# A change to a kernel

A Trainium2 kernel in raw Bass. Each change is traced through the code before it is run; then its result is given, and at the end why.

## The inputs

From the reference program:

~~~python
kernel_name = 'mk_hybrid_d2_jaxref_r8_bd36d2'
~~~

The reference program's inputs, by name, type and shape:

~~~text
L0_attn_a_hidden_states: float32 [16, 256, 128]
L0_attn_a_Wq: float32 [1024, 128]
L0_attn_a_bq: float32 [1024]
L0_attn_a_Wk: float32 [1024, 128]
L0_attn_a_bk: float32 [1024]
L0_attn_a_Wv: float32 [1024, 128]
L0_attn_a_bv: float32 [1024]
L0_attn_a_Wo: float32 [128, 1024]
L0_attn_a_bo: float32 [128]
L0_attn_b_w_qkv: float32 [128, 384]
L0_attn_b_w_out: float32 [128, 128]
L0_ffn_w_gate: int32 [384, 128]
L0_ffn_w_up: int32 [384, 128]
L0_ffn_w_down: int32 [128, 384]
L1_attn_a_w_attn: float32 [384, 128]
L1_attn_a_w_proj: float32 [128, 128]
L1_attn_b_Wq: float32 [128, 128]
L1_attn_b_bq: float32 [128]
L1_attn_b_Wk: float32 [128, 128]
L1_attn_b_bk: float32 [128]
L1_attn_b_Wv: float32 [128, 128]
L1_attn_b_bv: float32 [128]
L1_attn_b_Wo: float32 [128, 128]
L1_attn_b_bo: float32 [128]
L1_attn_b_U: float32 [8, 8]
L1_attn_b_V: float32 [8, 8]
L1_ffn_w_gate: float32 [352, 128]
L1_ffn_w_up: float32 [352, 128]
L1_ffn_w_down: float32 [128, 352]
~~~

## The kernel

This version passes the check below. Parts that the changes do not touch are left out, as marked.

~~~python
from contextlib import ExitStack
import concourse.bass as bass
import numpy as np
from concourse import mybir
F32 = mybir.dt.float32
F32R = mybir.dt.float32r
BF16 = mybir.dt.bfloat16
I32 = mybir.dt.int32
ACT = mybir.ActivationFunctionType
ALU = mybir.AluOpType
AX = mybir.AxisListType
P = 128
SEQS, TOK, DIM = 16, 256, 128
TILES = TOK // P
BATCH = SEQS
RING = 2
FIRST = 2
HEADS = 16
BIG_D = 64
BIG = HEADS * BIG_D
CHUNKS = BIG // P
SD = DIM // HEADS
CHUNK = 64
# ... lines 24 to 27 left out
HID0, HID1 = 384, 352
H0C = HID0 // P
H1C = [P, P, HID1 - 2 * P]
# ... lines 31 to 37 left out
AHEAD = {"band": None, "causal": "ffn0", "chunk": "ffn0", "lowrank": "ffn1", "end": "ffn1"}
ATTENTIONS = ("band", "causal", "chunk", "lowrank")
SMALL = ("causal", "chunk", "lowrank")
CONSTANT = ("band", "lowrank")
UNITS = [(kind, b) for kind in (*ATTENTIONS, "end") for b in range(BATCH)]
SCORE_FILLS = {"band": 6, "causal": 6, "chunk": 2, "lowrank": 8}
# ... lines 44 to 49 stand in the diff
def forward_steps(kind):
    return norm_steps(AHEAD[kind]) + [("ffn", 1), ("hid", 1), ("ffn", 2), ("hid", 2)]
def finish_steps(kind):
    steps = [*(("quant", i) for i in range(len(QUANT_OPS))), ("ffn", 3)] if AHEAD[kind] == "ffn1" else []
    return steps + [("down",), ("res",)]
# ... lines 55 to 81 left out
def work(kind, step):
    name, i = step[0], step[-1] if len(step) > 1 else 0
    big, low, fp4 = kind == "band", kind == "lowrank", AHEAD[kind] == "ffn1"
    first = step[-1] == 0
    narrow = name == "S" and kind in ("band", "causal") and not first
    return {
# ... lines 88 to 97 left out
        "down": [("pe", 1.34)],
        "res": [("dve", 0.34), ("sp", 0.5)] if kind == "end" else [("dve", 1.35), ("pool", 0.85)],
        "qk": [("pe", 1.43), ("dve", 1.56), ("pool", 1.21)] if big else [("pe", 0.72 if low else 1.43)],
# ... lines 101 to 106 stand in the diff
        "score": [("pe", {"band": 0.78, "causal": 0.56 if i > 1 else 0.77, "chunk": 0.3, "lowrank": 0.24}.get(kind)), ("dve", 1.13)],
        "parts": [("pool", 1.0)],
        "nm": [("pe", 0.12), ("act", 0.28)],
        "S": [("pe", {"band": 0.99 if narrow else 1.74, "causal": 0.55 if narrow else 0.8, "chunk": 0.52, "lowrank": 0.48}.get(kind)),
# ... lines 111 to 118 left out
        "out": [("pe", 3.7 if big else 0.5), ("dve", 1.35), ("pool", 0.85)],
    }[name]
def needs(u, step, eng):
# ... lines 122 to 127 stand in the diff
            yield u, ("low", True), "dve"
        if step == ("ffn", 3):
            yield u, ("quant", 2), "pool"
        if name == "down":
            yield (u, ("ffn", 3), "act") if AHEAD[kind] == "ffn1" else (u, ("hid", 2), "dve")
# ... lines 133 to 235 left out
    if eng == "sp" and name == "stack":
        yield u, ("cast", 1), "pool"
        if u == BATCH:
            yield u, ("zero",), "pool"
        if u >= BATCH + RING:
            yield u - RING, LAST_S[UNITS[u - RING][0]], "pe"
# ... lines 242 to 248 stand in the diff
WAKE = {"pe": 0.05, "act": 0.03, "dve": 0.03, "pool": 0.07, "sp": 0.1}
LEAD = {
    "pe": {
        "tail": {"band": -1.574, "causal": 26.104, "chunk": 10.753, "lowrank": -0.884},
        "finish": {"causal": -2.336, "chunk": -0.206, "lowrank": -0.262, "end": -0.693},
# ... lines 254 to 281 left out
def released_by(u, step):
    name, small = step[0], UNITS[u][0] != "band"
# ... lines 284 to 290 left out
def queued():
    stages = {stage: [] for stage in STAGES}
    for u, (kind, _) in enumerate(UNITS):
        if kind != "band":
            stages["forward"] += [(u, step) for step in forward_steps(kind)]
            stages["finish"] += [(u, step) for step in finish_steps(kind)]
# ... lines 297 to 302 stand in the diff
    for stage, steps in stages.items():
        for u, step in steps:
            before_this = None
            for eng, time in work(UNITS[u][0], step):
                waits = [*needs(u, step, eng)] + [before_this] * (before_this is not None)
                queues[stage, eng].append((u, step, time, waits))
                before_this = (u, step, eng)
    earlier = {(u, step, eng): waits + [(*q[i - 1][:2], eng)] * (i > 0)
               for (_, eng), q in queues.items() for i, (u, step, _, waits) in enumerate(q)}
# ... lines 312 to 325 left out
def make_plan():
# ... lines 327 to 329 left out
    order, slots = {eng: [] for eng in ENGINES}, {}
    held = [[] for _ in range(SLOTS)]
    left = sum(len(q) for q in queues.values())
    while left:
        known = [(done[of[-1]] if of else 0.0, s) for s, of in enumerate(held) if not of or of[-1] in done]
        slot_at, slot = min(known) if known else (None, None)
# ... lines 336 to 358 left out
        (stage, eng), (u, step, time, _) = key, queues[key][heads[key]]
# ... lines 360 to 369 left out
ORDER, SLOT, MODEL_END = make_plan()
# ... lines 371 to 377 left out
FRONT_NO = numbered("pe", "front", lambda u, step: step[0] in FRONT_FILLS)
# ... lines 379 to 386 left out
def build(nc, a, out):
    ctx = ExitStack()
    with ctx:
        def sb(name, shape, dt=F32):
            return ctx.enter_context(nc.sbuf_tensor(name, shape, dt))
# ... lines 392 to 394 left out
        def sem(name, kept=False):
            s = ctx.enter_context(nc.semaphore(name))
            if not kept:
                loop_sems.append(s)
            return s
        ident = sb("ident", [P, P])
# ... lines 401 to 409 left out
                "chunk": sb("rope_chunk", [P, 2, TOK])}
        bias_qk = sb("bias_qk", [P, CHUNKS, 4])
        band_qk = [sb(f"band_qk{i}", [P, CHUNKS, 4, P], F32R) for i in range(2)]
        band_v = [sb(f"band_v{i}", [P, BIG], F32R) for i in range(2)]
        band_o = sb("band_o", [P, CHUNKS, DIM])
        small_qkv = {n: [sb(f"{n}_qkv{i}", [P, 5, P], F32R) for i in range(2)] for n in SMALL}
        small_o = {n: sb(f"{n}_o", [P, DIM]) for n in SMALL}
        low_bias = sb("low_bias", [P, 3])
        const_row = [sb(f"const_row{i}", [1, DIM]) for i in range(2)]
        const = {n: sb(f"const_{n}", [P, DIM]) for n in CONSTANT}
        int_gu = sb("int_gu", [P, H0C, 2, P], F32R)
        int_d = sb("int_d", [P, H0C, DIM])
        fp4_gu = [sb(f"fp4_gu{i}", [P, 2, HID1], F32R) for i in range(2)]
        fp4_d = sb("fp4_d", [P, 3, DIM])
        x = sb("x", [P, BATCH, TILES, DIM])
        stats6 = sb("stats6", [P, TILES, 6])
# ... lines 426 to 431 stand in the diff
        band_r = sb("band_r", [P, RING, CHUNKS, 2, TOK])
        band_rb = sb("band_rb", [P, CHUNKS, 2, TOK], BF16)
        band_va = sb("band_va", [P, RING, TILES, HEADS, BIG_D])
        parts = sb("parts", [P, 3, 2, TOK], BF16)
# ... lines 436 to 450 left out
        small_d = sb("small_d", [P, 2, TOK])
        ctxT = sb("ctxT", [P, CHUNKS, TOK])
        va_flat = band_va[:, 0].rearrange("p t h d -> p (t h d)")
# ... lines 454 to 462 left out
        at = 2 * half_r + TILES * HID1
# ... lines 464 to 467 left out
        NW = 6 * P + HID1
        rb_flat = band_rb[:].rearrange("p j q n -> p (j q n)").bitcast(F32)
        xq = rb_flat[:, 2 * NQ + 2 * NQ // BLOCK:2 * NQ + 2 * NQ // BLOCK + TOK].rearrange("p (t c) -> p t c", t=TILES)
        def quant_buffers(flat, n):
# ... lines 472 to 484 stand in the diff
        rstd_ready = sem("rstd_ready")
        xn_ready = sem("xn_ready")
        const_added = sem("const_added")
        front_full = sem("front_full")
        back_full = sem("back_full")
        slot_free = [sem(f"slot_free{i}") for i in range(SLOTS)]
        xh_ready = sem("xh_ready")
# ... lines 492 to 497 stand in the diff
        rest1 = sem("rest1")
        cast2 = sem("cast2")
# ... lines 500 to 516 left out
        dve_link = sem("dve_link")
        loads = [sem(f"load{i}", kept=True) for i in range(len(a["loads"]))]
        set_act = sem("set_act", kept=True)
# ... lines 520 to 525 stand in the diff
            def by_block(v):
                return v.rearrange("p (b e) -> p b e", e=BLOCK)
            def spread(v):
                return v.unsqueeze(2).to_broadcast([P, blocks, BLOCK])
            ops = (
                lambda: v.tensor_reduce(amax, by_block(src), axis=AX.X, op=ALU.max, apply_absolute_value=True),
                lambda: v.tensor_scalar(amax, amax, 1.0 / 6.0, 1e-12 / keep, ALU.mult, ALU.max),
                lambda: v.reciprocal(rs, amax),
                lambda: v.tensor_tensor(by_block(qx), by_block(src), spread(rs), ALU.mult),
                lambda: v.tensor_scalar(qp.bitcast(I32), qx.bitcast(I32), 0x7F800000, None, ALU.bitwise_and),
                lambda: v.tensor_scalar(qp, qp, 1.0, 1.5 * 2.0 ** 22, ALU.max, ALU.mult),
                lambda at, blocks: v.tensor_tensor(qx[:, at], qx[:, at], qp[:, at], ALU.add),
                lambda at, blocks: v.tensor_tensor(qx[:, at], qx[:, at], qp[:, at], ALU.subtract),
                lambda at, blocks: v.tensor_tensor(by_block(dst[:, at]), by_block(qx[:, at]),
                                                   amax[:, blocks].unsqueeze(2).to_broadcast([P, blocks.stop - blocks.start, BLOCK]), ALU.mult))
            for i in which:
                if i < 6:
                    last = ops[i]()
                    link(last)
                    continue
                for k in range(pieces):
                    part = slice(k * blocks // pieces, (k + 1) * blocks // pieces)
                    last = ops[i](slice(part.start * BLOCK, part.stop * BLOCK), part)
                    if i < len(ops) - 1 or k < pieces - 1:
                        link(last)
            return last
        staged = [0]
# ... lines 553 to 565 stand in the diff
        st_intd = probs_i[:, H0C * 2 * P:H0C * 3 * P]
        st_lb, st_bv = ctxT[:, 0, 0:3], ctxT[:, 1, 0:CHUNKS]
        st_bo = ctxT[0:1, 2, :].rearrange("p (a b) -> p a b", a=2)
# ... lines 569 to 601 stand in the diff
                nc.gpsimd.memset(minus_half[:], -0.5)
# ... lines 603 to 608 stand in the diff
            def _(dve):
                linked = [0]
                def link(ins):
                    linked[0] += 1
                    ins.then_inc(dve_link, 1)
                    dve.wait_ge(dve_link, linked[0])
# ... lines 615 to 641 stand in the diff
                link(split(low, st_lowf))
                link(nc.vector.tensor_copy(small_o["lowrank"][:], slots[:, 0, 512:512 + P]))
                nc.vector.tensor_copy(low_bias[:], slots[:, 0, 704:707]).then_inc(set_dve, 1)
                loaded(dve, "bo")
                dve.wait_ge(set_pe, 2)
# ... lines 647 to 662 stand in the diff
                    return nc.tensor.matmul(o, lhsT, rhs, start=start, stop=stop)
                loaded(pe, "low", "diag", "low_bias", "ident", "band_o", "bv")
                for i, d in enumerate((0, 0, 1)):
                    mm(slots[:, 0, i * P:(i + 1) * P], st_low[:, i, :], st_diag[:, d, :])
                    mm(slots[:, 0, 704 + i:705 + i], st_diag[:, d, :], st_lb[:, i:i + 1])
# ... lines 668 to 685 stand in the diff
        first_sem, last_sem = loop_sems[0].num, loop_sems[-1].num
        assert last_sem - first_sem + 1 == len(loop_sems)
        def clear_semaphores():
# ... lines 689 to 699 left out
        qbase = [before(u, {kind: 1 for kind in AHEAD if AHEAD[kind] == "ffn1"}) for u in range(n_units + 1)]
        def last_exp(u):
            return BACK_NO[u, LAST_S[UNITS[u][0]]]
        def slot(u, step):
            return slots[:, SLOT[u, step][0], :]
        def free_sem(u, step):
            return slot_free[SLOT[u, step][0]]
        def released(eng, u, step):
            eng.wait_ge(slot_free[SLOT[u, step][0]], SLOT[u, step][1] + 1)
# ... lines 709 to 716 left out
            if kind == "lowrank":
                return i // 4, 4 * (i % 4), 4, TOK
            return (0, 8 * i, 8, P) if i < 2 else (1, 4 * (i - 2), 4, TOK)
# ... lines 720 to 727 stand in the diff
                        sp.wait_ge(x_final, b + 1)
                        sp.dma_start(out[b].rearrange("(t p) c -> p t c", p=P), x[:, b]).then_inc(stored, 16)
                    if step != ("stack",):
                        return
                    s = sbase[u]
                    sp.wait_ge(split_done, s + 1)
                    if s:
                        sp.wait_ge(stack_loaded, 64 * s)
                    for part, t, n in ((0, 0, 3), (1, 3, 2), (2, 5, 1)):
                        sp.dma_start(scratch[0, t:t + n].rearrange("t p n -> p t n"),
                                     parts[:, part:part + 1, 0, :].to_broadcast([P, n, TOK])).then_inc(scratch_written, 16)
                    for t, n in ((0, 3), (3, 2), (5, 1)):
                        sp.dma_start(scratch[1, t:t + n].rearrange("t p n -> p t n"),
                                     parts[:, 0:n, 1, :]).then_inc(scratch_written, 16)
                    sp.wait_ge(scratch_written, WRITES * (s + 1))
                    sp.wait_ge(back_full, last_exp(max(u - RING, BATCH - RING) if s < RING else u - RING) + 1)
                    sp.wait_ge(stack_zeroed, 1)
                    for qk in range(2):
                        rows = scratch[qk].rearrange("t (d h) n -> (t d) h n", h=HEADS)
                        for half in range(2):
                            sp.dma_start(stack[qk][64 * half:64 * half + KROWS, b % RING],
                                         rows[:, half::2, :]).then_inc(stack_loaded, 16)
                walk("sp", front_half, None)
                sp.wait_ge(stored, 16 * BATCH)
            @block.gpsimd
            def _(pool):
# ... lines 754 to 759 left out
                def link(ins):
                    linked[0] += 1
                    ins.then_inc(pool_link, 1)
                    pool.wait_ge(pool_link, linked[0])
                def norm(u, ahead):
                    b = UNITS[u][1]
                    xn = xn_ffn if ahead else xn_attn
                    if ahead and u == BATCH:
                        pool.wait_ge(pv_done, gbase[BATCH - RING + 1])
                    elif ahead and qbase[u]:
                        pool.wait_ge(xq_scaled, qbase[u])
                    elif u > BATCH * ahead:
                        pool.wait_ge(front_full, FRONT_NO[u - 1, ("xT", ahead)] + 1)
                    pool.wait_ge(rstd_ready, RSTD_NO[u, ahead] + 1)
                    for t in range(TILES):
                        nc.gpsimd.tensor_scalar(xn[:, t, :], x[:, b, t, :], mean_var[:, b, t, 0:1],
                                                rstd[:, b, t:t + 1], ALU.subtract, ALU.mult).then_inc(xn_ready, 1)
                def negated_maxima(u):
# ... lines 778 to 784 left out
                    src, rest = nmx[:, u % 2], nmx_d[:]
# ... lines 786 to 789 left out
                    nc.gpsimd.tensor_tensor(p3, twice(rest), p2, ALU.subtract).then_inc(nm_ready, 1)
                def clear_values():
                    pool.wait_ge(pv_done, gbase[BATCH])
                    link(nc.gpsimd.memset(small_va, 0.0))
                    nc.gpsimd.memset(small_va[:, :, :, :, SD:SD + 1].rearrange("p b t h d -> p (b t h) d"), 1.0).then_inc(values_clear, 1)
                def front_half(u, step):
# ... lines 796 to 802 left out
                    if step == ("rope",) and kind != "lowrank":
                        pool.wait_ge(rope_ready, 2 * (sbase[u] + 1))
                        nc.gpsimd.tensor_tensor(small_r, small_r, small_d[:], ALU.add).then_inc(rot_ready, 1)
# ... lines 806 to 811 left out
                    if step == ("zero",):
                        pool.wait_ge(back_full, last_exp(BATCH - RING) + 1)
                        nc.gpsimd.memset(band_flat[:, 0:2 * half_r], 0.0).then_inc(stack_zeroed, 1)
                    if step == ("xq", 1):
                        pool.wait_ge(xq_scaled, qbase[u] + 1)
# ... lines 817 to 826 left out
                    if kind == "band" and step[0] == "qk":
# ... lines 828 to 832 left out
                        part = rope_part[:, n % 2]
# ... lines 834 to 848 left out
            def _(act):
# ... lines 850 to 855 left out
                def ffn(u, i):
                    kind = AHEAD[UNITS[u][0]]
                    n, F = FRONT_NO[u, ("ffn", i)], slot(u, ("ffn", i))
# ... lines 859 to 867 left out
                    else:
                        act.wait_ge(front_full, n + 1)
                        F = F.rearrange("p (t c) -> p t c", t=TILES)
# ... lines 871 to 874 left out
                             F[0:H1C[2], :, 2 * P:3 * P]).then_inc(free_sem(u, ("ffn", i)), 1)
# ... lines 876 to 949 left out
            def _(dve):
                linked = [0]
                def link(ins):
                    linked[0] += 1
                    ins.then_inc(dve_link, 1)
                    dve.wait_ge(dve_link, linked[0])
# ... lines 956 to 968 left out
                def low_part(u, ahead):
                    hi, lo = xT_ffn if ahead else xT_attn
                    dve.wait_ge(xh_ready, LOW_NO[u, ahead] + 1)
                    nc.vector.tensor_tensor(lo[:], slot(u, ("xT", ahead))[:, 0:TOK], hi[:], ALU.subtract).then_inc(free_sem(u, ("xT", ahead)), 1)
                def ffn(u, i):
                    kind = AHEAD[UNITS[u][0]]
                    F = slot(u, ("ffn", i))
# ... lines 976 to 984 left out
                    if kind == "ffn0":
                        w = 2 if i == 1 else 1
                        F = F[:, 0:512 * w].rearrange("p (w g c) -> p w g c", w=w, g=2)
# ... lines 988 to 994 left out
                    nc.vector.tensor_tensor(h_out, g_out, up, ALU.mult).then_inc(free_sem(u, ("ffn", i)), 1)
                def quantise_hidden(u, i):
                    if i == 0:
                        released(dve, u, ("ffn", 1))
                        released(dve, u, ("ffn", 2))
                        if qbase[u]:
                            dve.wait_ge(hq_ready, qbase[u])
# ... lines 1002 to 1004 left out
                def down(u):
                    n, b = FRONT_NO[u, ("down",)], UNITS[u][1]
                    dve.wait_ge(front_full, n + 1)
                    xb = x[:, b].rearrange("p t c -> p (t c)")
                    scale = 0.5 / 127.0 ** 3 if AHEAD[UNITS[u][0]] == "ffn0" else 0.5
                    nc.vector.scalar_tensor_tensor(xb, slot(u, ("down",))[:, 0:TOK], scale, xb, ALU.mult, ALU.add).then_inc(free_sem(u, ("down",)), 1)
# ... lines 1011 to 1017 left out
                def maxima(u, step):
# ... lines 1019 to 1021 left out
                    dve.wait_ge(front_full, FRONT_NO[u, step] + 1)
                    src = slot(u, step).rearrange("p (a j w) -> p a j w", a=2, w=width)
                    dst = nmx[:, u % 2, t, h:h + heads].rearrange("p (j a) -> p a j", a=2)
                    nc.vector.tensor_reduce(dst, src, axis=AX.X, op=ALU.max, negate=True).then_inc(free_sem(u, step), 1)
                def three_parts(out3, src, rest, done):
# ... lines 1027 to 1032 left out
                    nc.vector.tensor_tensor(p3, twice(rest), p2, ALU.subtract).then_inc(done, 1)
                def front_half(u, step):
# ... lines 1035 to 1044 left out
                    if name == "st":
                        if b == 0:
                            dve.wait_ge(x0_loaded, 16 * FIRST)
                        if b == FIRST:
                            dve.wait_ge(x_loaded, 16 * (BATCH - FIRST))
# ... lines 1050 to 1052 left out
                    if kind == "band" and name == "qk":
# ... lines 1054 to 1057 left out
                        dve.wait_ge(front_full, n + 1)
# ... lines 1059 to 1066 left out
                        dve.sem_inc(free_sem(u, step), 1)
                    if name == "rope":
                        n = FRONT_NO[u, ("qk", 0)]
                        dve.wait_ge(front_full, n + 1)
                        if sbase[u]:
                            dve.wait_ge(split_done, sbase[u])
                        F = slot(u, ("qk", 0)).rearrange("p (qk rot c) -> p rot qk c", qk=2, rot=2)
                        if kind == "lowrank":
                            link(nc.vector.tensor_scalar(small_r[:, 0], F[:, 0, 0], low_bias[:, 0:1], None, ALU.add))
                            link(nc.vector.tensor_scalar(small_r[:, 1], F[:, 0, 1], low_bias[:, 1:2], None, ALU.add))
                            dve.sem_inc(free_sem(u, ("qk", 0)), 1)
                            dve.sem_inc(rot_ready, 1)
                        else:
                            for i, products in enumerate((small_r, small_d[:])):
                                nc.vector.tensor_tensor(products, F[:, i], twice(rope[kind][:, i]), ALU.mult).then_inc(rope_ready, 1)
                            dve.wait_ge(rope_ready, 2 * (sbase[u] + 1))
# ... lines 1083 to 1088 stand in the diff
                    if name == "den":
                        n = BACK_NO[u, step]
                        dve.wait_ge(back_full, n + 1)
                        den = slot(u, step)[:, 0:TOK].rearrange("p (t j r) -> p t j r", t=TILES, j=4)[:, :, :, 0:GROUPS]
                        nc.vector.reciprocal(rden[:].rearrange("p t (g j) -> p t j g", g=GROUPS), den).then_inc(free_sem(u, step), 1)
                        released(dve, u, step)
                        three_parts(rd3, rden[:], nmx_r[:], rden_ready)
                    if name == "scale":
                        n, g = BACK_NO[u, step], step[1]
                        dve.wait_ge(back_full, n + 1)
                        part = ctxT[:, 2 * g:2 * g + 2, :]
                        nc.vector.tensor_tensor(part, slot(u, step).rearrange("p (c n) -> p c n", c=2)[:, :, 0:TOK], part, ALU.mult).then_inc(free_sem(u, step), 1)
                    if name == "ctx":
# ... lines 1102 to 1105 left out
                        nc.vector.tensor_tensor(ctxn[:, t, :].rearrange("p (h d) -> p h d", d=SD), view[:, :, 0:SD],
                                                rden[:, t, :].unsqueeze(2).to_broadcast([P, HEADS, SD]), ALU.mult).then_inc(free_sem(u, step), 1)
                    if name == "out":
# ... lines 1109 to 1113 left out
                        nc.vector.tensor_tensor(xb, slot(u, step)[:, 0:TOK], xb, ALU.add).then_inc(free_sem(u, step), 1)
# ... lines 1115 to 1118 left out
            def _(pe):
                def mm(o, lhsT, rhs, start=True, stop=True, shared=False):
                    return nc.tensor.matmul(o, lhsT, rhs, start=start, stop=stop, skip_group_check=shared)
# ... lines 1122 to 1129 left out
                def take(u, step):
                    at, filled = SLOT[u, step]
                    if filled:
                        pe.wait_ge(slot_free[at], filled)
                    return slots[:, at, :]
# ... lines 1135 to 1140 left out
                def transposed_norm(u, ahead):
                    F = take(u, ("xT", ahead))
                    if ahead and AHEAD[UNITS[u][0]] == "ffn1":
                        pe.wait_ge(xq_ready, qbase[u] + 1)
                    else:
                        pe.wait_ge(xn_ready, 2 * (XN_NO[u, ahead] + 1))
                    src = xq if ahead and AHEAD[UNITS[u][0]] == "ffn1" else xn_ffn if ahead else xn_attn
                    for t in range(TILES):
                        last = nc.tensor.transpose(F[:, t * P:(t + 1) * P], src[:, t, :], ident[:])
                    last.then_inc(front_full, 1)
                def ffn(u, i):
                    kind = AHEAD[UNITS[u][0]]
                    if i < 3:
                        F = take(u, ("ffn", i))
                        released(pe, u, ("xT", True))
                        if kind == "ffn0":
                            for j in ((0, 1) if i == 1 else (2,)):
                                for g in range(2):
                                    o = F[:, (j % 2) * 512 + g * TOK:(j % 2) * 512 + (g + 1) * TOK]
# ... lines 1160 to 1165 stand in the diff
                    else:
                        F = take(u, ("ffn", 3))
                        pe.wait_ge(hq_ready, qbase[u] + 1)
# ... lines 1169 to 1171 left out
                        last.then_inc(front_full, 1)
                def down(u):
                    kind = AHEAD[UNITS[u][0]]
                    F = take(u, ("down",))
# ... lines 1176 to 1183 left out
                    for t in range(TILES):
                        for j, n in enumerate(rows):
                            last = mm(F[:, t * P:(t + 1) * P], hid[0:n, j, t * P:(t + 1) * P], w[0:n, j, :], j == 0, j == 2)
                    last.then_inc(front_full, 1)
                def front_half(u, step):
                    kind, b = UNITS[u]
# ... lines 1190 to 1195 stand in the diff
                        transposed_norm(u, step[1])
                    if name == "score":
                        row_scores(u, step)
                    if name in ("qk", "v"):
                        F = take(u, step)
# ... lines 1201 to 1214 left out
                        last.then_inc(front_full, 1)
                def row_scores(u, step):
                    kind, b = UNITS[u]
                    F = take(u, step)
                    t, h0, heads, width = score_part(kind, step[1])
                    if kind == "band":
                        pe.wait_ge(band_cast, (b + 1) * CHUNKS)
# ... lines 1222 to 1227 left out
                    for h in range(h0, h0 + heads):
                        at = (h - h0) // 2 * width
# ... lines 1230 to 1236 left out
                        if kind == "chunk":
                            for c in range(2):
                                at = slice(t * P + c * CHUNK, t * P + (c + 1) * CHUNK)
# ... lines 1240 to 1242 left out
                    last.then_inc(front_full, 1)
                def scores(u, step):
# ... lines 1245 to 1248 left out
                    F = take(u, step)
# ... lines 1250 to 1261 left out
                    for pair in zip(heads[0::2], heads[1::2]):
                        at = (pair[0] - heads[0]) // 2 * width
# ... lines 1264 to 1278 left out
                def values(u, g):
# ... lines 1280 to 1303 left out
                    if kind == "band":
                        for cc in range(2):
                            for kt in range(2):
                                for tile in range(2):
                                    i = 2 * cc + tile
                                    p, at = probs_of(i, kt)
                                    o = ctx_ps[64 * tile:64 * tile + 64, 0, cc * TOK:(cc + 1) * TOK]
                                    mm(o[:, at], band_va[:, b % RING, kt, 4 * g + i, :], p, kt == 0, kt == 1)
                        for kt in range(2):
                            for i in range(4):
                                p, at = probs_of(i, kt)
                                last = mm(ctx_ps[32 * i:32 * i + 32, 1, at], one_col[:, GROUPS - 1 - g:GROUPS - 1 - g + 32], p, g == 0 and kt == 0, True, shared=True)
                    else:
                        for kt in range(2):
                            for i in range(4):
                                p, at = probs_of(i, kt)
# ... lines 1320 to 1327 left out
                def back_half(u, step):
# ... lines 1329 to 1369 left out
                    if name == "out":
# ... lines 1371 to 1373 left out
                        for t in range(TILES):
                            o = B[:, t * P:(t + 1) * P]
                            for j in range(chunks):
                                w = band_o[:, j, :] if kind == "band" else small_o[kind][:]
                                src = ctxT[:, j if kind == "band" else 4, t * P:(t + 1) * P]
# ... lines 1379 to 1387 left out
def _layout(inputs):
# ... lines 1389 to 1414 left out
    qk = w4.transpose(3, 1, 0, 2).reshape(P, 2, CHUNKS * 2 * P)
# ... lines 1416 to 1424 left out
    small = []
# ... lines 1426 to 1432 left out
    diag = np.zeros((3, P, P), np.float32)
# ... lines 1434 to 1436 left out
        diag[1, s, s] = v["L1_attn_b_V"]
        diag[2, s, s] = v["L1_attn_b_U"]
    d["diag"] = diag.transpose(1, 0, 2)
    d["low_bias"] = np.stack([v["L1_attn_b_bq"], v["L1_attn_b_bk"], v["L1_attn_b_bv"]], 1)
    gu = np.stack([v["L0_ffn_w_gate"], v["L0_ffn_w_up"]]).reshape(2, H0C, P, DIM)
    d["int_gu"] = gu.transpose(3, 1, 0, 2).reshape(P, H0C * 2 * P)
# ... lines 1443 to 1451 stand in the diff
    arrays = _layout(inputs)
    nc = bacc.Bacc("TRN2", target_bir_lowering=False, num_devices=1)
    a = {"loads": _LOADS}
# ... lines 1455 to 1460 left out
~~~

## The check

Each version is built for the chip and then run in the instruction-level simulator with its race detector on. The run must end, and the outputs must be finite and agree with the reference within bounds. A version can fail by a data race, a semaphore race, a deadlock, NaN or inf, wrong values, a read of memory that it has not written, or a refusal by the build. The simulator fills memory that was never written with NaN and refuses most reads of bytes that still belong to an earlier tile. The race detector takes semaphore waits and drains, with what follows from them, as order. Queue order serves between TensorE's matmuls and transposes, except in the row-tile case below; on another engine it does not order a compute instruction's write after an earlier compute instruction's read, whatever the distance. It also counts as data races, when nothing orders them, two engines on one PSUM bank and 32-partition quadrant, reads included; two matmuls from different row tiles of one tiling mode into one bank and quadrant; and two Pool instructions in which different Q7 cores both read or both write the same 16 partitions, the cores being counted from each operand's start partition. A wait on an engine's compute instruction covers its earlier compute instructions. Most reads of SBUF or PSUM bytes last written under another tensor's name are refused, padding included.

## Change 1, to the kernel above

~~~diff
--- before.py
+++ after.py
@@ -44,6 +44,7 @@
 EXP_FILLS = {"band": 2, "causal": 2, "chunk": 1, "lowrank": 2}
 EXP_GROUPS = {"band": 4, "causal": 4, "chunk": 2, "lowrank": 4}
 SLOTS = 3
+WEIGHTS_AT = 5
 def norm_steps(ahead):
     quantised = [("xq", i) for i in range(len(XQ_OPS))] if ahead == "ffn1" else []
     return [("xn", bool(ahead)), *quantised, ("xT", bool(ahead)), ("low", bool(ahead))]
@@ -101,6 +102,8 @@
         "rope": [("dve", 0.8)] if low else [("dve", 1.3), ("pool", 1.25)],
         "cast": [("act", 0.52)] if big else [("act", 0.52), ("pool", 1.1)],
         "clear": [("pool", 3.0)],
+        "fp4q": [("dve", 4.3)],
+        "fp4t": [("pe", 0.4), ("dve", 0.8 if i == 2 else 1.15)],
         "zero": [("pool", 4.5)],
         "stack": [("sp", 7.6)],
         "v": [("pe", 1.4), ("act", 0.92)] if big else [("pe", 0.67), ("act", 0.28)],
@@ -122,6 +125,8 @@
     kind, name = UNITS[u][0], step[0]
     same = u and AHEAD[UNITS[u - 1][0]] == AHEAD[kind]
     if eng == "pe":
+        if name == "fp4t":
+            yield u, ("fp4q", step[1]), "dve"
         if name == "xT":
             yield u, ("xq", 1) if step[1] and AHEAD[kind] == "ffn1" else ("xn", step[1]), "pool"
         if name == "ffn" and step[1] < 3:
@@ -242,7 +247,7 @@
 LAST_S = {kind: ("S", EXP_GROUPS[kind] - 1, n - 1) for kind, n in EXP_FILLS.items()}
 LAST_V = {kind: ("V", n - 1) for kind, n in EXP_GROUPS.items()}
 BACK_FILLS = ("nm", "S", "den", "rden", "scale", "ctx", "ctxT", "out")
-FRONT_FILLS = ("xT", "ffn", "down", "qk", "v", "score")
+FRONT_FILLS = ("xT", "ffn", "down", "qk", "v", "score", "fp4t")
 ENGINES = ("pe", "act", "dve", "pool", "sp")
 STAGES = ("tail", "finish", "forward", "operands", "maxima", "back")
 SETTLE = {"pe": 0.18, "act": 0.12, "dve": 0.1, "pool": 0.08, "sp": 4.0}
@@ -297,6 +302,9 @@
         if kind != "end":
             for stage, steps in (("operands", operand_steps), ("maxima", maxima_steps), ("back", back_steps), ("tail", tail_steps)):
                 stages[stage] += [(u, step) for step in steps(kind)]
+    for i in range(3):
+        at = stages["operands"].index((WEIGHTS_AT + i, ("st",)))
+        stages["operands"][at:at] = [(WEIGHTS_AT + i, ("fp4q", i)), (WEIGHTS_AT + i, ("fp4t", i))]
     at = stages["operands"].index((BATCH, ("stack",)))
     stages["operands"][at:at] = [(BATCH, ("clear",)), (BATCH, ("zero",))]
     queues = {(stage, eng): [] for stage in stages for eng in ENGINES}
@@ -426,6 +434,7 @@
         mean_var = sb("mean_var", [P, BATCH, TILES, 2])
         var_eps = sb("var_eps", [P, BATCH, TILES])
         rstd = sb("rstd", [P, BATCH, TILES])
+        fp4_raw = sb("fp4_raw", [P, 6 * P + HID1])
         xn_attn = sb("xn", [P, TILES, DIM])
         xT_attn = [sb(f"xT{i}", [P, TOK], F32R) for i in range(2)]
         rope_part = sb("rope_part", [P, 2, 2, 2, TOK])
@@ -472,13 +481,15 @@
             cuts = [0, n, 2 * n, 2 * n + n // BLOCK, 2 * n + 2 * n // BLOCK]
             return [flat[:, lo:hi] for lo, hi in zip(cuts, cuts[1:])]
         hidden_q = quant_buffers(rb_flat, NQ)
+        part_words = parts[:].rearrange("p a b n -> p (a b n)").bitcast(F32)
+        weight_q = [small_d[:].rearrange("p a n -> p (a n)"), part_words[:, 0:3 * P], part_words[:, 3 * P:3 * P + 64], part_words[:, 3 * P + 64:3 * P + 128]]
         tokens_q = quant_buffers(va_flat[:, TOK + 1024:], TOK)
         slots = ps("slots", [P, SLOTS, 1024])
         ctx_ps = ps("ctx_ps", [P, TILES, 512])
         WRITES = 16 * 6
         scratch = nc.dram_tensor("scratch", [2, TERMS, P, TOK], BF16, kind="Internal").ap()
-        x0_loaded = sem("x0_loaded")
-        x_loaded = sem("x_loaded")
+        x0_loaded = sem("x0_loaded", kept=True)
+        x_loaded = sem("x_loaded", kept=True)
         x_final = sem("x_final")
         stored = sem("stored")
         var_ready = sem("var_ready")
@@ -492,6 +503,7 @@
         part_ready = sem("part_ready")
         band_sum = sem("band_sum")
         band_cast = sem("band_cast")
+        weights_quantised = sem("weights_quantised")
         rope_ready = sem("rope_ready")
         rot_ready = sem("rot_ready")
         cast1 = sem("cast1")
@@ -520,6 +532,7 @@
         set_dve = sem("set_dve", kept=True)
         set_pe = sem("set_pe", kept=True)
         set_ones = sem("set_ones", kept=True)
+        set_high = sem("set_high", kept=True)
         def quantise(v, link, buffers, dst, src, n, keep, which, pieces=1):
             blocks = n // BLOCK
             qx, qp, amax, rs = (buf[:, 0:k] for buf, k in zip(buffers, (n, n, blocks, blocks)))
@@ -553,13 +566,11 @@
         def stage(n):
             staged[0] += n
             return band_flat[:, staged[0] - n:staged[0]]
-        st_qk = stage(CHUNKS * 4 * P // 2)
+        st_qk = [stage(CHUNKS * 4 * P // 2), va_flat]
         st_v = stage(BIG)
         st_small = stage(2 * 5 * P).rearrange("p (a b c) -> p a b c", a=2, b=5)
         st_low = stage(4 * P).rearrange("p (a b) -> p a b", a=4)
         st_diag = stage(3 * P).rearrange("p (a b) -> p a b", a=3)
-        st_fp4 = stage(NW)
-        st_fp4q = stage(NW)
         st_lowf = stage(3 * P)
         probs_i = probs[:].rearrange("p a b c d -> p (a b c d)").bitcast(I32)
         st_int = probs_i[:, 0:H0C * 2 * P]
@@ -569,33 +580,41 @@
         targets = {
             "ident": ident[:], "ident_bf": ident_bf[:], "mask": mask[:], "pick": pick[:], "one_col": one_col[:],
             "rope_band": rope["band"][:], "rope_causal": rope["causal"][:], "rope_chunk": rope["chunk"][:],
-            "bias_qk": bias_qk[:], "band_qk_a": st_qk, "band_v": st_v, "band_o": band_o[:],
+            "bias_qk": bias_qk[:], "band_qk_a": st_qk[0], "band_qk_b": st_qk[1], "band_v": st_v, "band_o": band_o[:],
             "small": st_small, "causal_o": small_o["causal"][:], "chunk_o": small_o["chunk"][:],
             "low": st_low, "diag": st_diag, "low_bias": st_lb, "bv": st_bv, "bo": st_bo,
             "int_gu": st_int, "int_d": st_intd,
         }
+        def qk_half(part, i):
+            half = CHUNKS // 2
+            return band_qk[part][:, i * half:(i + 1) * half].rearrange("p a b c -> p (a b c)")
         def loaded(eng, *names):
             for n in names:
                 eng.wait_ge(loads[a["loads"].index(n)], 16)
+        def load_tokens(sp, b, landed):
+            sp.dma_start(x[:, b], a["x"][b].rearrange("(t p) c -> p t c", p=P)).then_inc(landed, 16)
         with nc.Block() as block:
             @block.sync
             def _(sp):
                 for n in a["loads"]:
                     if n in targets:
                         sp.dma_start(targets[n], a[n]).then_inc(loads[a["loads"].index(n)], 16)
-                sp.wait_ge(set_dve, 1)
-                sp.dma_start(st_qk, a["band_qk_b"]).then_inc(loads[a["loads"].index("band_qk_b")], 16)
-                sp.wait_ge(loads[a["loads"].index("band_qk_b")], 16)
+                    if n == "bo":
+                        for b in range(FIRST):
+                            load_tokens(sp, b, x0_loaded)
+                for b in range(FIRST, BATCH):
+                    load_tokens(sp, b, x_loaded)
+                loaded(sp, *targets)
             @block.gpsimd
             def _(pool):
-                nc.gpsimd.memset(st_fp4, 0.0).then_inc(set_act, 1)
+                nc.gpsimd.memset(fp4_raw[:], 0.0).then_inc(set_act, 1)
                 pool.wait_ge(set_act, 1)
                 for n, (lo, hi) in {"fp4_g": (0, 3), "fp4_u": (3, 6)}.items():
                     i = a["loads"].index(n)
-                    pool.dma_start(st_fp4[:, lo * P:(lo + 2) * P].rearrange("p (t c) -> p t c", t=2),
+                    pool.dma_start(fp4_raw[:, lo * P:(lo + 2) * P].rearrange("p (t c) -> p t c", t=2),
                                    a[n][0:2 * P, :].rearrange("(t p) c -> p t c", p=P)).then_inc(loads[i], 16)
-                    pool.dma_start(st_fp4[0:H1C[2], (lo + 2) * P:(lo + 3) * P], a[n][2 * P:HID1, :]).then_inc(loads[i], 16)
-                pool.dma_start(st_fp4[:, 6 * P:NW], a["fp4_d"]).then_inc(loads[a["loads"].index("fp4_d")], 16)
+                    pool.dma_start(fp4_raw[0:H1C[2], (lo + 2) * P:(lo + 3) * P], a[n][2 * P:HID1, :]).then_inc(loads[i], 16)
+                pool.dma_start(fp4_raw[:, 6 * P:NW], a["fp4_d"]).then_inc(loads[a["loads"].index("fp4_d")], 16)
                 nc.gpsimd.memset(ones[:], 1.0).then_inc(set_ones, 1)
                 nc.gpsimd.memset(nm3[:], 0.0)
                 nc.gpsimd.memset(rd3[:], 0.0)
@@ -603,6 +622,15 @@
                 nc.gpsimd.memset(eps[:], EPS)
             @block.scalar
             def _(act):
+                loaded(act, "band_qk_a")
+                nc.scalar.activation(qk_half(0, 0), st_qk[0], ACT.Copy).then_inc(set_high, 1)
+                loaded(act, "band_v")
+                nc.scalar.activation(band_v[0][:], st_v, ACT.Copy).then_inc(set_high, 1)
+                loaded(act, "band_qk_b")
+                nc.scalar.activation(qk_half(0, 1), st_qk[1], ACT.Copy).then_inc(set_high, 1)
+                loaded(act, "small")
+                for i, n in enumerate(("causal", "chunk")):
+                    nc.scalar.activation(small_qkv[n][0][:], st_small[:, i], ACT.Copy).then_inc(set_high, 1)
                 loaded(act, "pick")
                 nc.scalar.activation(wide_pick[:], pick[:].unsqueeze(2).to_broadcast([P, HEADS, BIG_D]), ACT.Copy)
             @block.vector
@@ -615,27 +643,17 @@
                 def split(parts, src):
                     link(nc.vector.tensor_copy(parts[0], src))
                     return nc.vector.tensor_tensor(parts[1], src, parts[0], ALU.subtract)
-                half = CHUNKS // 2
-                loaded(dve, "band_qk_a")
-                flat = [w[:, 0:half].rearrange("p a b c -> p (a b c)") for w in band_qk]
-                split(flat, st_qk).then_inc(set_dve, 1)
-                loaded(dve, "band_v")
-                link(split([w[:] for w in band_v], st_v))
-                loaded(dve, "small")
+                def low_part(high, low, src, n):
+                    dve.wait_ge(set_high, n)
+                    link(nc.vector.tensor_tensor(low, src, high, ALU.subtract))
+                low_part(qk_half(0, 0), qk_half(1, 0), st_qk[0], 1)
+                low_part(*(w[:] for w in band_v), st_v, 2)
+                low_part(qk_half(0, 1), qk_half(1, 1), st_qk[1], 3)
                 for i, n in enumerate(("causal", "chunk")):
-                    link(split([w[:] for w in small_qkv[n]], st_small[:, i]))
+                    low_part(*(w[:] for w in small_qkv[n]), st_small[:, i], 4 + i)
                 loaded(dve, "int_gu", "int_d")
                 link(nc.vector.tensor_copy(int_gu[:].rearrange("p a b c -> p (a b c)"), st_int))
                 link(nc.vector.tensor_copy(int_d[:].rearrange("p a b -> p (a b)"), st_intd))
-                loaded(dve, "fp4_d")
-                for n in ("fp4_g", "fp4_u"):
-                    dve.wait_ge(loads[a["loads"].index(n)], 32)
-                for i in range(2):
-                    at = slice(i * NW // 2, (i + 1) * NW // 2)
-                    last = quantise(nc.vector, link, hidden_q, st_fp4q[:, at], st_fp4[:, at], NW // 2, 1.0, range(9))
-                    if i == 0:
-                        link(last)
-                last.then_inc(set_dve, 1)
                 dve.wait_ge(set_pe, 1)
                 link(nc.vector.tensor_copy(st_lowf, slots[:, 0, 0:3 * P]))
                 low = [w[:, 0:3, :].rearrange("p a b -> p (a b)") for w in small_qkv["lowrank"]]
@@ -647,16 +665,8 @@
                 for i in range(2):
                     nc.vector.tensor_tensor(const_row[i][:], slots[0:1, 1, 512 * i:512 * i + P], st_bo[:, i], ALU.add).then_inc(set_dve, 1)
                 dve.wait_ge(set_pe, 3)
-                for i in range(2):
-                    link(split([w[:, i, :] for w in fp4_gu], ctx_ps[:, i, 0:HID1]))
-                link(nc.vector.tensor_copy(fp4_d[:, 0:2, :].rearrange("p a b -> p (a b)"), slots[:, 2, 0:2 * P]))
-                link(nc.vector.tensor_copy(fp4_d[0:H1C[2], 2, :], slots[0:H1C[2], 2, 2 * P:3 * P]))
-                dve.wait_ge(set_pe, 4)
                 for i, n in enumerate(CONSTANT):
                     nc.vector.tensor_copy(const[n][:], slots[:, 1, 512 * i + P:512 * i + 2 * P])
-                loaded(dve, "band_qk_b")
-                flat = [w[:, half:CHUNKS].rearrange("p a b c -> p (a b c)") for w in band_qk]
-                link(split(flat, st_qk))
             @block.tensor
             def _(pe):
                 def mm(o, lhsT, rhs, start=True, stop=True):
@@ -668,18 +678,10 @@
                 mm(slots[:, 0, 512:512 + P], st_diag[:, 2, :], st_low[:, 3, :]).then_inc(set_pe, 1)
                 for j in range(CHUNKS):
                     mm(slots[0:1, 1, 0:P], st_bv[:, j:j + 1], band_o[:, j, :], j == 0, j == CHUNKS - 1)
+                pe.wait_ge(set_dve, 1)
+                mm(slots[0:1, 1, 512:512 + P], low_bias[:, 2:3], small_o["lowrank"][:]).then_inc(set_pe, 1)
+                pe.wait_ge(set_ones, 1)
                 pe.wait_ge(set_dve, 3)
-                mm(slots[0:1, 1, 512:512 + P], low_bias[:, 2:3], small_o["lowrank"][:]).then_inc(set_pe, 1)
-                for i in range(2):
-                    for j, n in enumerate(H1C):
-                        nc.tensor.transpose(ctx_ps[:, i, j * P:j * P + n],
-                                            st_fp4q[0:n, (3 * i + j) * P:(3 * i + j + 1) * P], ident[0:n, 0:n])
-                for j, n in enumerate(H1C):
-                    last = nc.tensor.transpose(slots[0:n, 2, j * P:(j + 1) * P],
-                                               st_fp4q[:, 6 * P + j * P:6 * P + j * P + n], ident[:])
-                last.then_inc(set_pe, 1)
-                pe.wait_ge(set_ones, 1)
-                pe.wait_ge(set_dve, 5)
                 for i in range(2):
                     last = mm(slots[:, 1, 512 * i + P:512 * i + 2 * P], ones[:], const_row[i][:])
                 last.then_inc(set_pe, 1)
@@ -720,8 +722,6 @@
         with nc.Block() as block:
             @block.sync
             def _(sp):
-                for b in range(BATCH):
-                    sp.dma_start(x[:, b], a["x"][b].rearrange("(t p) c -> p t c", p=P)).then_inc(x_loaded if b >= FIRST else x0_loaded, 16)
                 def front_half(u, step):
                     kind, b = UNITS[u]
                     if kind == "end" and step == ("res",):
@@ -1083,6 +1083,24 @@
                             dve.sem_inc(free_sem(u, ("qk", 0)), 1)
                     if name == "score":
                         maxima(u, step)
+                    if name == "fp4q":
+                        i = step[1]
+                        if i == 0:
+                            loaded(dve, "fp4_d")
+                            for n in ("fp4_g", "fp4_u"):
+                                dve.wait_ge(loads[a["loads"].index(n)], 32)
+                        piece = fp4_raw[:, 3 * P * i:3 * P * (i + 1) if i < 2 else 6 * P + HID1]
+                        quantise(nc.vector, link, weight_q, piece, piece, 3 * P if i < 2 else HID1, 1.0, range(9)).then_inc(weights_quantised, 1)
+                    if name == "fp4t":
+                        i = step[1]
+                        F = slot(u, step)
+                        dve.wait_ge(front_full, FRONT_NO[u, step] + 1)
+                        if i < 2:
+                            link(nc.vector.tensor_copy(fp4_gu[0][:, i, :], F[:, 0:HID1]))
+                            nc.vector.tensor_tensor(fp4_gu[1][:, i, :], F[:, 0:HID1], fp4_gu[0][:, i, :], ALU.subtract).then_inc(free_sem(u, step), 1)
+                        else:
+                            link(nc.vector.tensor_copy(fp4_d[:, 0:2, :].rearrange("p a b -> p (a b)"), F[:, 0:2 * P]))
+                            nc.vector.tensor_copy(fp4_d[0:H1C[2], 2, :], F[0:H1C[2], 2 * P:3 * P]).then_inc(free_sem(u, step), 1)
                 def back_half(u, step):
                     kind, b = UNITS[u]
                     name = step[0]
@@ -1160,6 +1178,9 @@
                                     mm(o, int_gu[:, j, g, :], xT_ffn[0][:], True, False)
                                     last = mm(o, int_gu[:, j, g, :], xT_ffn[1][:], False, True)
                         else:
+                            if not qbase[u] and i == 1:
+                                for k in range(3):
+                                    released(pe, WEIGHTS_AT + k, ("fp4t", k))
                             for g in range(2):
                                 last = mm_split(F[:, g * 512:g * 512 + HID1], tokens(xT_ffn, i - 1), [w[:, g, :] for w in fp4_gu])
                         last.then_inc(front_full, 1)
@@ -1190,6 +1211,16 @@
                     name = step[0]
                     if name == "ffn":
                         ffn(u, step[1])
+                    if name == "fp4t":
+                        i = step[1]
+                        F = take(u, step)
+                        pe.wait_ge(weights_quantised, i + 1)
+                        for j, n in enumerate(H1C):
+                            if i < 2:
+                                last = nc.tensor.transpose(F[:, j * P:j * P + n], fp4_raw[0:n, (3 * i + j) * P:(3 * i + j + 1) * P], ident[0:n, 0:n])
+                            else:
+                                last = nc.tensor.transpose(F[0:n, j * P:(j + 1) * P], fp4_raw[:, 6 * P + j * P:6 * P + j * P + n], ident[:])
+                        last.then_inc(front_full, 1)
                     if name == "down":
                         down(u)
                     if name == "xT":
@@ -1443,9 +1474,9 @@
     d["int_d"] = v["L0_ffn_w_down"].T.reshape(H0C, P, DIM).transpose(1, 0, 2).reshape(P, H0C * DIM)
     d["fp4_g"], d["fp4_u"], d["fp4_d"] = v["L1_ffn_w_gate"], v["L1_ffn_w_up"], v["L1_ffn_w_down"]
     return {k: np.ascontiguousarray(w) for k, w in d.items()}
-_LOADS = ["low", "diag", "low_bias", "ident", "band_qk_a", "band_v", "small", "band_o", "bv", "bo", "int_gu", "int_d",
+_LOADS = ["low", "diag", "low_bias", "ident", "band_qk_a", "band_v", "band_qk_b", "small", "band_o", "bv", "bo", "int_gu", "int_d",
           "fp4_g", "fp4_u", "fp4_d", "bias_qk", "ident_bf", "mask", "pick", "one_col", "rope_band", "rope_causal", "rope_chunk",
-          "causal_o", "chunk_o", "band_qk_b"]
+          "causal_o", "chunk_o"]
 def kernel(**inputs):
     import concourse.bacc as bacc
     from concourse.bass_utils import run_bass_kernel_spmd
~~~

### Trace

1. Hunks in order.
- `WEIGHTS_AT = 5`; `work` gains "fp4q" (DVE) and "fp4t" (PE, DVE); `needs` gains fp4t on fp4q; `FRONT_FILLS` gains "fp4t".
- `queued` inserts fp4q/fp4t i before `(5 + i, ("st",))` in "operands".
- New SBUF `fp4_raw` [128, 1120] F32; `weight_q` views over `small_d` and `parts`.
- `x0_loaded`, `x_loaded` become kept; new `weights_quantised` (loop), `set_high` (kept).
- Setup: `band_qk_b` staged in `va_flat`; token loads move into setup; ACT makes high parts, DVE low parts; fp4 quantise and transposes leave setup; `set_dve`, `set_pe` are renumbered.
- Main block: SP token loads leave; DVE and PE gain fp4q/fp4t; the first ffn1 unit gains three `released` waits.
- `_LOADS` is reordered.

2. Does `va_flat` hold `band_qk_b`? The first staging area is `CHUNKS * 4 * P // 2` = 8*4*128/2 = 2048 floats. `va_flat` is `band_va[:, 0]` flattened, 2*16*64 = 2048. The sizes agree. The bytes keep the name band_va, and no printed setup line other than the load writes them.

3. ACT against DVE in setup. ACT increments `set_high` after qk half 0 (1), band_v (2), qk half 1 (3), causal (4), chunk (5). DVE waits 1, 2, 3, 4, 5 in that order, for i = 0, 1 through `4 + i`. DVE does not wait for the loads itself; each ACT copy was issued after `loaded(act, ...)`, so `set_high` carries the load with it. The result `src - high` is exact whichever way ACT rounds into F32R.

4. Do the renumbered semaphores meet? `set_dve`: 1 at the `low_bias` copy, 2 and 3 at the const_row adds. PE waits 1 before the product of `low_bias` and `small_o["lowrank"]`; the latter was linked just before. PE waits 3 before the `ones` product. `set_pe`: 1 after the low products, 2 after slot 1 column 512, 3 after `ones`. DVE waits 1, 2, 3. No cycle: PE 1, DVE 1, PE 2, DVE 3, PE 3. PE writes slot 1 while DVE reads slot 0; a slot is 1024 floats, two whole banks, so the banks differ. The `ones` product into slot 1 comes after `set_dve` 3, that is after both reads.

5. Unlinked tail: the two `const` copies are now the last DVE work of setup. Does anything order their slot 1 reads before the main block's fills? The end of `nc.Block` stands between. Pool's memsets of `nm3` and `rd3` and ACT's `wide_pick` also have no increment in setup and feed other engines later. The lines after the block are left out in part, so the join itself is unseen; printed code already depends on it.

6. Kept semaphores. Is `assert last_sem - first_sem + 1 == len(loop_sems)` still true? The two now-kept names are the first `sem(...)` calls printed, so the range begins at `x_final`; `set_high` comes among the kept ones after `set_ones`; `weights_quantised` lies inside the range. Contiguous, as far as printed. Token DMAs may still be in flight as the clear runs, yet their semaphores are outside it. DVE waits 16*FIRST = 32 on one and 16*14 = 224 on the other; setup issues 2 and 14 loads.

7. fp4 data arrival. Pool memsets `fp4_raw`, waits `set_act` 1, then loads columns 0:256 and 256:384 (96 rows), 384:640 and 640:768, and 768:1120. Rows 96 to 127 of the short tiles stay zero, hence written. DVE waits `fp4_d` 16 and g, u at 32 (two DMAs each). The full counts match what the Trainium skill states of DMA completion, that only the full increment means all data landed.

8. Quantise widths. Pieces are 0:384, 384:768, 768:1120, so n = 384, 384, 352. The earlier calls used n = 560 and NQ, among others; BLOCK divides 560. If NQ is TILES*HID1 = 704, BLOCK divides 16 and every piece boundary falls on a block edge; its definition is left out. `weight_q`: qx from 512 floats of `small_d`, qp 384 floats of `parts`, amax and rs 64 each, ending at word 512 of 768. With BLOCK 16 that needs 24 or 22 blocks. In place `src = dst`: src is read by ops 0 and 3, dst written by op 8, with links between.

9. Is `amax` overwritten by the next piece before op 8 has read it? Op 8 is unlinked. DVE's fp4t i waits `front_full` from PE transposes that waited `weights_quantised >= i + 1`, and op 8 makes that increment. Within the operands queue fp4t i precedes fp4q i + 1, so the order is closed.

10. Who else touches `small_d` and `parts` around units 5 to 7? Printed users are the small units' rope, cast and stack, u >= 16, later in the operands queue. DVE's rope for unit 16 follows fp4q 2 and its fp4t wait; Pool touches `small_d` after `rope_ready`. For `parts`, the cast needs rotated data from that rope; its wait lines are left out, so this closes through data flow only.

11. PE fp4t: `take` waits for the slot; transposes write F[:, 0:128], 128:256, 256:352 for i < 2, and [0:128, 0:128], [0:128, 128:256], [0:96, 256:384] for i = 2. Everything is within the first bank, with row start 0 throughout, so no different row tiles. DVE reads F[:, 0:352], or 0:256 and [0:96, 256:384]: exactly the written bytes. The first reader is linked and the second increments `slot_free` once, so refills are ordered and the count of one per fill holds. F32R high parts come from a DVE copy, then a subtract, as before.

12. Weights at use: the first ffn1 unit is u = 48 with `qbase` 0. At i == 1 PE waits the three slot releases, before any `fp4_gu` read and long before `down` reads `fp4_d`. These thresholds concern old fills, so no deadlock arises. A count met by a different increment? Refills of a slot follow its release through `take`, so the k-th increment is fixed.

13. Plan: fp4q and fp4t pass through the same `queues`, with the PE need yielded. `released_by` is left out in its body; whether it names DVE for "fp4t" is unseen. `operand_steps("band")` containing `("st",)` is likewise unseen, though DVE's front_half handles "st".

14. Space: `fp4_raw` adds 4480 bytes per partition. The total cannot be formed from the printed allocations; the large known ones already come near 200 KiB, so this is the least certain point. Placing the quantise scratch in `small_d` and `parts` limits the growth to this tensor.

15. Weighing: no printed line gives a race, a stuck wait or an unwritten read. The riskiest new access is the scratch in `small_d`/`parts` reused across pieces, closed by DVE's `front_full` wait behind PE's `weights_quantised` wait. The remaining doubt is SBUF space and the unseen plan lines. The forecast is a pass.

Verdict before the run: it passes the check (chance of passing: 75 in 100).

### Result

The version passed the check. It also gave the right result on a Trainium2 chip.

## Why change 1 passed

A near version failed with a data race:

~~~text
RaceCondition: Single-core race (core 0)
READ(rope_band) without proper synchronization with prior op WRITE(rope_band) that updates load21 to 16, but this READ only waited on load21 >= 0. The prior op is SDMA packets on HWDGE queue of SP (qSPDynamicHW) engines 0,1,2,3,4,5,6,7,8,9,10,11,12,13,14,15 (#20 on engine 0).
Prior Instruction I-72 :  SP DMACopy out=[dt.float32@rope_band_set:[[512, 128], [1, 512]]] in=[dt.float32@in_rope_band_set:[[512, 128], [1, 512]]] queue=qSPDynamicHW mode=Copy oob_is_err=True cce_op=AluOpType.bypass single_packet=False ant_dge_precooked=True  update:S[load21]+=16
[cut]
~~~

From that version to this one:

~~~diff
--- before.py
+++ after.py
@@ -605,4 +605,5 @@
                 for b in range(FIRST, BATCH):
                     load_tokens(sp, b, x_loaded)
+                loaded(sp, *targets)
             @block.gpsimd
             def _(pool):
~~~

The easiest break is a constant that the main block reads without a wait. The change moves `band_qk_b` from the end of `_LOADS` to index 6, while `rope_band` stands at index 21 and is loaded later. In the starting kernel `band_qk_b` was issued last, after `sp.wait_ge(set_dve, 1)`. SP and DVE both waited for it. Every load but the three fp4 ones used the one SP queue, and the Trainium skill says that an SDMA engine's semaphore increment lands only after its earlier writes, so that wait likely covered the tables too.

Both late waits are gone. The load waits now in setup reach only some names; the last on this queue is ACT's `loaded(act, "pick")`, index 19, before `rope_band`. The line `loaded(sp, *targets)` takes over: SP waits 16 on every load in `targets` before its setup program ends.

The near version differs by that line alone. Its message says that the read of `rope_band` "only waited on load21 >= 0" after I-72, the SP DMA that raises `load21` to 16. The reader is cut off; it is likely the band "qk" work. The deciding rule is that the bytes that a DMA on the SP queue loads need, before a compute engine reads them, its semaphore's full count, or a wait on a later load of the same queue that covers them.

The trace in hindsight. The forecast was right, but no step tested the wait that decides the near version. Step 1 never lists `loaded(sp, *targets)`, and step 5 asks about the end of the block only for unlinked compute, closing with "printed code already depends on it". The removed `band_qk_b` waits were not followed to `rope_band`.

Step 14 is false: "the large known ones already come near 200 KiB"; the printed sizes add up to about 177 KiB per partition with `fp4_raw`.

Steps 5, 6, 8, 10, 13 and 14 rested partly on left-out lines. The pass settles for this build the space doubt, the plan's handling of "fp4t", the contiguous semaphore range and the `parts` reuse. Steps 4, 9 and 11 hold on recount.

To carry over. When a change moves or drops the last-issued load whose wait also covered earlier loads on that queue, list every loaded name that later code reads without its own wait, and find the line that now waits for its full count.
